# A change to a kernel

A Trainium2 kernel in raw Bass. Each change is traced through the code before it is run; then its result is given, and at the end why.

## The inputs

From the reference program:

~~~python
kernel_name = 'mk_adaln_d1_jaxref_r4_df1b01'
~~~

The reference program's inputs, by name, type and shape:

~~~text
L0_attn_x: float32 [4, 2048, 512]
L0_attn_Wqkv: float32 [1536, 512]
L0_attn_bqkv: float32 [1536]
L0_attn_Wo: float32 [512, 512]
L0_attn_bo: float32 [512]
L0_ffn_gate_weight: float32 [128, 512]
L0_ffn_gate_up_proj: float32 [48, 384, 512]
L0_ffn_down_proj: float32 [48, 512, 192]
L0_ffn_old_to_new: int32 [128]
L0_c: float32 [4, 512]
L0_wmod: float32 [512, 3072]
~~~

## The kernel

This version passes the check below. Parts that the changes do not touch are left out, as marked.

~~~python
from contextlib import ExitStack
import numpy as np
import concourse.bass as bass
from concourse import mybir
F32 = mybir.dt.float32
F32R = mybir.dt.float32r
BF16 = mybir.dt.bfloat16
I32 = mybir.dt.int32
ALU = mybir.AluOpType
ACT = mybir.ActivationFunctionType
AX = mybir.AxisListType
P = 128
NB, T, C, H, HD = 4, 2048, 512, 16, 32
KT = C // P
CH = 512
NCH = T // CH
TPC = CH // P
NT = T // P
GH = P // HD
NG = H // GH
NTOK = NB * T
NOLD, NEW, TOPK = 128, 48, 8
CAP, INTER = 192, 192
HALF = CAP // 2
GATE = C + NEW
ROW = GATE + C
NROW = NTOK + CAP
EPS = 1e-5
SCALE = float(HD) ** -0.5
NEG = -1e30
FLOOR = -104.0
TURN, HELD = 8, 4
BIG = 16384.0
SA, CA1, GA, SB, CB1, GB = range(6)
K_ID, K_NEG = 0, 128
K_I48, K_B16, K_P1, K_BD, K_DUM, K_T4, K_MH = 640, 704, 720, 721, 729, 745, 749
KEPT = 753
K_U, K_ONE, K_MT = KEPT, KEPT + 128, KEPT + 256
NK = 1265
ONE = 1
def constants():
# ... lines 42 to 55 left out
    k[:, K_MH:K_MH + TPC] = -0.5
    return k
def rope_tables():
    d = np.arange(HD // 2, dtype=np.float32)
    theta = np.power(np.float32(10000.0), (-np.power(np.float32(2.0), d) / np.float32(HD)).astype(np.float32)).astype(np.float32)
    pos = np.arange(1, T + 1, dtype=np.float32)
    ang = (theta[:, None] * pos[None, :]).astype(np.float32)
    cos = np.cos(ang).astype(np.float32)
    sin = np.sin(ang).astype(np.float32)
    return (np.tile(np.concatenate([cos, cos]), (GH, 1)),
            np.tile(np.concatenate([-sin, sin]), (GH, 1)))
def plan():
    return [(qb, c, min(CH, (qb + 1) * P - c * CH)) for qb in range(NT) for c in range(qb // TPC + 1)]
TILES = plan()
NTILE = len(TILES)
SHAPES = ((2, 2), (3, 2, 3), (3, 3, 3, 3), (3, 3, 3, 3, 2, 2))
ROUNDS = [(j, tuple(range(sum(shape[:r]), sum(shape[:r + 1])))) for j, shape in enumerate(SHAPES) for r in range(len(shape))]
NR = len(ROUNDS)
NPT, NSM, LAG = 12, 4, 3
N_JOIN = 2 * NCH - 1
NS1 = NS2 = 3
NCK = NCH * NG
def extent(j, k):
    r = max(k - TPC * j, 0)
    first = 0 if (j, k) == (0, 1) else r * P
    return first, (r + 1) * P - first if k >= TPC * j else 0
def tile_at(j, k):
    return 2 * j * (j + 1) + k
FIRST_ROUND = [min(r for r in range(NR) if ROUNDS[r][0] == j) for j in range(NCH)]
LAST_ROUND = [max(r for r in range(NR) if ROUNDS[r][0] == j) for j in range(NCH)]
LAST_USE = {(j, i): r for r, (j, ks) in enumerate(ROUNDS) for i in range(len(ks))}
N_SUM = sum(len(ks) - 1 for _, ks in ROUNDS)
SUMS = [sum(len(ks) - 1 for _, ks in ROUNDS[:r + 1]) for r in range(NR)]
ROUND_OF = {tile_at(j, k): r for r, (j, ks) in enumerate(ROUNDS) for k in ks}
def front():
    def tiles(j):
        return [("max", 0, i) for i in range(NTILE) if TILES[i][0] // TPC == j]
    def parts(j, ct):
        return [("turn", j, ct), ("upper", j, ct), ("lower", j, ct)]
    spread = [[] for _ in range(NCK)]
    spread[3] = tiles(0)
    spread[6], spread[7] = tiles(1)[:4], tiles(1)[4:]
    spread[8] = [("most", 0, 0)]
    spread[9] = [("row", 0, 0), ("negated", 0, 0)]
    for i, step in enumerate(tiles(2)):
        spread[10 + i // 3].append(step)
    spread[14], spread[15] = tiles(3)[:4], tiles(3)[4:8]
    for j in range(NCH - 1):
        spread[NG * j].append(("stat", j + 1))
        spread[NG * j + 1].append(("xhat", j + 1))
        for ct in range(KT):
            spread[NG * j + 2] += parts(j + 1, ct)
    out = []
    for n in range(NCK):
        j, g = divmod(n, NG)
        maxima = [step for step in spread[n] if step[0] == "max"]
        out += [("proj", n, 0)] + maxima[0:1]
        if n:
            out += [("sum", n - 1), ("high", n - 1), ("split", n - 1)]
        out += [("proj", n, 1), ("shuffle", n), ("mul", n, 0), ("mul", n, 1)] + maxima[1:2]
        out += [("vproj", j, g)] + maxima[2:] + [step for step in spread[n] if step[0] != "max"]
    return out + [("sum", NCK - 1), ("high", NCK - 1), ("split", NCK - 1), ("second",)]
FIRST_HALF = sum(qb < NT // 2 for qb, _, _ in TILES)
LAST_CHUNK = sum(qb < NT - TPC for qb, _, _ in TILES) + 8
TILES_FROM = 2
FIRST_TILES_FROM = 4
OUT_AT = (10, 10, 11, 12, 13, 14, 15, 16)
def stream():
    closing = [[] for _ in range(NR * H + 12)]
    beside = [[] for _ in range(NR * H)]
    negated = {}
    for i in range(LAST_CHUNK, NTILE):
        beside[(i - LAST_CHUNK) // 4].append(("max", 0, i))
    beside[2].append(("most", 0, 1))
    beside[3] += [("row", 0, 1), ("negated", 0, 1)]
    for hh in range(1, H):
        late = TILES_FROM if hh > 1 else FIRST_TILES_FROM
        at, span = NR * (hh - 1) + late, NR + 1 - late
        for i in range(NTILE):
            beside[at + i * span // NTILE].append(("max", hh, i))
            if i in (FIRST_HALF - 1, NTILE - 1):
                half, n = int(i >= FIRST_HALF), at + i * span // NTILE
                beside[n + 1].append(("most", hh, half))
                beside[n + 2].insert(0, ("row", hh, half))
                negated[n + 2] = ("negated", hh, half)
    for n, step in negated.items():
        beside[n].insert(2, step)
    for hh in range(H):
        for j in range(NCH):
            n = NR * hh + LAST_ROUND[j] + LAG
            closing[n].append(("copy", hh, j))
            if hh == H - 1 and j < NCH - 1:
                closing[n + 2] += [("join", NG - 1, j), *(("inverse", NG - 1, j, i) for i in range(TPC))]
                closing[n + 3].append(("scale", NG - 1, j))
            elif hh % GH == GH - 1 and hh < H - 1:
                closing[n + 3].append(("join", hh // GH, j))
                for i in range(TPC):
                    closing[n + 3 + i // 2].append(("inverse", hh // GH, j, i))
                closing[n + 5].append(("scale", hh // GH, j))
    last = NR * (H - 1)
    for i, t in enumerate(OUT_AT):
        closing[last + t].append(("out", *divmod(i, TPC)))
        if i == TPC - 1:
            closing[last + t].append(("moments",))
    closing[last + NR].append(("normed",))
    closing[NR * (H - 3)].append(("fold",))
    closing[last - 1].append(("widen", 0))
    closing[last + 5].append(("widen", 1))
    out = []
    for n in range(0, NR * H + 12, 2):
        if n < NR * H:
            here = [divmod(n, NR), divmod(n + 1, NR)]
            tiles = [("score", hh, r, k) for hh, r in here for k in ROUNDS[r][1]]
            aside = beside[n] + beside[n + 1]
            for i in range(max(len(tiles), len(aside))):
                out += tiles[i:i + 1] + aside[i:i + 1]
            out += [("plus", *of) for of in here]
        if 2 <= n < NR * H + 2:
            out += [("value", *divmod(n - 2, NR)), ("value", *divmod(n - 1, NR))]
        out += closing[n] + closing[n + 1]
    return out
NV, NPT_B = NR * H, NTILE * H
def moved(nn):
    return 16 * sum(3 if m % NCH == 0 else 4 for m in range(nn % 2, nn + 1, 2))
STEPS = front() + stream()
USES = [step for step in STEPS if step[0] in ("max", "row")]
EMPTIED = {step: n + 1 for n, step in enumerate(step for step in STEPS if step[0] in ("max", "vproj"))}
FIRST = [step for step in STEPS if step[0] in ("turn", "proj", "vproj")]
N_USE, N_ROW, N_DVE, N_FIRST, N_V = len(USES), 2 * H, len(EMPTIED), len(FIRST), NT
N_QT = N_FIRST - N_V
NFB = 5
def taken_by(step):
    return [use for use in FIRST if use[0] != "vproj"].index(step) + 1
def routing():
    out = [("join", NG - 1, NCH - 1)]
    for j in range(NCH):
# ... lines 192 to 195 left out
        if j:
            out.append(("slot", j - 1))
        else:
            out += [("inverse", NG - 1, NCH - 1, i) for i in range(TPC)] + [("scale", NG - 1, NCH - 1), ("widen", 2)]
        out.append(("gate", j))
        if j and more:
            out += [("out", j + 1, 2), ("out", j + 1, 3)]
        if more:
            out.append(("stat", j + 1))
        if j == 0:
            out.append(("widen", 3))
        out += [("back", j, t) for t in range(TPC)] + [("old", j, 0), ("old", j, 1)]
        if j == NCH - 1:
            out.append(("lead_stat", j))
        out.append(("new", j))
        if j == NCH - 1:
            out.append(("lead_xhat", j))
        if more:
            out.append(("norm", j + 1))
        out.append(("place", j))
    return out + [("lead", NCH - 1), ("slot", NCH - 1)]
TERMS = ((0, 0), (1, 0), (0, 1))
ROUTING = routing()
TURNED = [step for step in ROUTING if step[0] in ("turn", "back", "old", "place")]
N_TURNED = len(TURNED)
def copied(n):
    return sum(step[0] != "place" for step in TURNED[:n])
class Chain:
    def __init__(self, eng, sem, per):
        self.eng, self.sem, self.per = eng, sem, per
    def begin(self, n):
        self.base, self.k = n * self.per, 0
    def link(self, ins, passed=None):
        ins.then_inc(self.sem, 1)
        self.k += 1
        self.eng.wait_ge(self.sem, ONE + self.base + self.k)
        if passed is not None:
            self.eng.sem_inc(passed, 1)
    def end(self):
        assert self.k == self.per, self.k
def adaln_block(nc, x, wqkv, bqk, bv, wo, bo, cT, wmod, gwT, o2n_col, o2n_row, wgu, wdn, cos, sin, kst, out):
    with ExitStack() as ctx:
        sems = []
        def sem(name, bumped=True):
            s = ctx.enter_context(nc.semaphore(name))
            if bumped:
                sems.append(s)
            return s
        def dram(name, shape, dt=F32):
            return nc.dram_tensor(name, shape, dt, kind="Internal").ap()
        modd = dram("modd", [NB, 6 * C])
        otd = dram("otd", [NB, NG, P, T])
        qkd = dram("qkd", [NB, NG, P, 4, T])
        wd = dram("wd", [P, 2, KT, 3, NG * P])
        vd = dram("vd", [NB, P, NT, NG * P])
        table = dram("table", [NROW, ROW])
        idxd = dram("idxd", [NEW * 256], I32)
        at = [0]
        def place(name, shape, dt):
            size = int(np.prod(shape[1:])) * (2 if dt == BF16 else 4)
            t = nc.alloc_sbuf_tensor_at(name, shape, dt, offset=BASE + at[0])
            at[0] += (size + 63) // 64 * 64
            return t
        BASE = (nc.sbuf_base + 63) // 64 * 64
        K = place("consts", [P, KEPT], F32)
# ... lines 261 to 264 left out
        idbf = place("idbf", [P, P], BF16)
        onesv = place("onesv", [P, HD], F32)
        mtbf = place("mtbf", [P, 2 * P], BF16)
        Mold = place("Mold", [P, NEW], F32)
# ... lines 269 to 274 left out
        PHASE = at[0]
        QK = place("QK", [P, 2, 2, T], F32R)
        QK_END = at[0]
        V = place("V", [P, 2, NT, P], F32)
        V_END = at[0]
# ... lines 280 to 282 left out
        OD_AT = at[0]
        od = place("od", [P, 2, CH], F32)
        den = place("den", [P, T], F32)
        OT_AT = at[0]
        ot = place("ot", [P, T], F32)
        FRONT_AT = at[0]
# ... lines 289 to 293 left out
        C_END = at[0]
        cs = place("cs", [P, 2, 2, CH], F32)
        W_AT = at[0]
        W = place("W", [P, 2, KT, 3, NG * P], F32R)
        W_END, at[0] = at[0], W_AT + 4 * KT * 3 * NG * P
# ... lines 299 to 305 left out
        SPARE_AT = at[0]
        vst = [vst0, place("vst1", [P, TPC, NG * P], F32)]
        at[0] = W_AT
# ... lines 309 to 313 left out
        at[0] = OD_AT
# ... lines 315 to 318 left out
        at[0] = QK_END - 8 * T
        hTl = place("hTl", [P, 2, KT, CH], F32R)
        at[0] = QK_END - 8 * T
        hraw = place("hraw", [P, 2, KT, CH], F32)
        assert at[0] <= QK_END
        at[0] = V_END - 4 * NT * P
        st = [st0, place("st1", [P, 4, CH], F32R)]
        assert at[0] <= V_END
        at[0] = PHASE
# ... lines 328 to 338 left out
        at[0] = FRONT_AT
# ... lines 340 to 345 left out
        at[0] = PHASE
# ... lines 347 to 362 left out
        POS_AT = at[0]
        pos = place("pos", [P, TPC, NEW], F32)
        at[0] = POS_AT
# ... lines 366 to 368 left out
        at[0] = SPARE_AT
# ... lines 370 to 378 left out
        at[0] = PHASE
# ... lines 380 to 384 left out
        it = place("it", [HALF, TURN, 2], I32)
        X = place("X", [HALF, HELD, 2, ROW], F32)
        Wg = place("Wg", [P, HELD, KT, 2 * INTER], F32)
        Wd = place("Wd", [HALF, HELD, 2, C], F32)
        XT = place("XT", [P, 2, 2, 2, CAP], F32)
# ... lines 390 to 393 left out
        PS = ctx.enter_context(nc.psum_tensor("PS", [P, 8, 512], F32))
        S1 = [PS[:, 0], PS[:, 1], PS[:, 2]]
        S2 = [PS[:, 3], PS[:, 4], PS[:, 5]]
        O = [PS[:, 6], PS[:, 7]]
        FB = [PS[:, 3 + i] for i in range(NFB)]
# ... lines 399 to 418 left out
        projected = sem("projected")
        valued = sem("valued")
        f_act = sem("f_act")
        h_upper = sem("h_upper")
# ... lines 423 to 434 left out
        ones_set = sem("ones_set")
# ... lines 436 to 452 left out
        o_free = sem("o_free")
        sum_done = sem("sum_done")
        joined = sem("joined")
        o_moved = [sem("o_moved0"), sem("o_moved1")]
# ... lines 457 to 506 left out
        ENGINES = 5
        LOADED = 6 * 16
        def batches(eng):
            with eng.Fori(0, NB - 1) as b:
                yield b
            yield NB - 1
        def last_batch(b):
            return isinstance(b, int)
        def later(ee, u, k):
            return (ee, u + k) if u + k < TURN else (ee + 1, u + k - TURN)
        def per_expert(eng, body):
            with eng.Fori(0, NEW // TURN - 1) as ee:
                for u in range(TURN):
                    body(ee, u, TURN)
            for u in range(TURN):
                body(NEW // TURN - 1, u, TURN - 1 - u)
        def gate_up_banks(u):
            b = 2 + 2 * (u % 2)
            return [PS[0:HALF, b + i, 0:2 * CAP].rearrange("p (k s) -> p k s", k=2) for i in range(2)]
        def wait_apart(eng, sem, value):
            eng.wait_ge(sem, value if sem in (scat, *xg_in) else ONE + value)
            eng.sem_inc(passed, 1)
        def meet(eng, n):
            eng.sem_inc(passed, 1)
            eng.drain().then_inc(phase, 1)
            wait_apart(eng, phase, ENGINES * n)
        block = ctx.enter_context(nc.Block())
        @block.sync
        def _(sp):
# ... lines 536 to 543 left out
            def load_tables(j):
                for i, of in enumerate((cos, sin)):
                    sp.dma_start(cs[:, j % 2, i], of[:, j * CH:(j + 1) * CH]).then_inc(cs_in[j % 2], 16)
            def load_lead(b):
                sp.dma_start(xin[0][:, :, :], x[b, 0].rearrange("(t p) c -> p t c", p=P)).then_inc(x_in[0], 16)
                load_tables(0)
                load_tables(1)
# ... lines 551 to 561 left out
            for b in batches(sp):
                def load_input(j):
                    sp.dma_start(xin[j % 2][:, :, :], x[b, j].rearrange("(t p) c -> p t c", p=P)).then_inc(x_in[j % 2], 16)
                meet(sp, 2 * b + 1)
                load_input(1)
                sp.dma_start(bvg[:, :], bv.rearrange("g p -> (g p)").partition_broadcast(P)).then_inc(bv_in, 16)
                def stack(hh, j, parts):
                    cols = slice(j * CH, (j + 1) * CH)
                    for blk, pair in enumerate((parts[:, 0::2], parts[:, 1:3], parts[:, 0::3])):
                        sp.dma_start(QK[blk * HD:(blk + 1) * HD, hh % 2, :, cols].bitcast(F32), pair).then_inc(qk_in[hh % 2][j], 16)
                def store_parts(n):
                    j, g = divmod(n, NG)
                    wait_apart(sp, q_lo, NCK * b + n + 1)
                    if g == 0:
                        stack(0, j, st[n % 2][0:HD].bitcast(F32))
                    sp.dma_start(qkd[b, g, :, :, j * CH:(j + 1) * CH], st[n % 2][:, :, :].bitcast(F32)).then_inc(st_out[n % 2], 16)
                def store_values(j):
                    own = slice(TPC * j, TPC * (j + 1))
                    wait_apart(sp, s1_dve, N_DVE * b + EMPTIED["vproj", j, TPC - 1])
                    sp.dma_start(vd[b, :, own, :], vst[j % 2][:, :, :]).then_inc(v_out[j % 2], 16)
                    sp.dma_start(V[:, 0, own, :], vst[j % 2][:, :, 0:P]).then_inc(v_out[j % 2], 16)
                def load_values(g):
                    if g >= 2:
                        wait_apart(sp, pv_done, NV * b + NR * GH * (g - 1))
                    sp.dma_start(V[:, g % 2], vd[b, :, :, g * P:(g + 1) * P]).then_inc(v_in[g % 2], 16)
                def move(hh, j):
                    nn = NCH * hh + j
                    own, cols = slice(hh % GH * HD, (hh % GH + 1) * HD), slice(j * CH, (j + 1) * CH)
                    if hh % GH == 0:
                        wait_apart(sp, ot_out[j], 16 * ((NG - 1) * b + hh // GH))
                    wait_apart(sp, o_free, NCH * H * b + nn + 1)
                    for slot_of, whole in enumerate((ot, o1, o2, den)):
                        if j or slot_of != 2:
                            sp.dma_start(whole[own, cols], od[slot_of * HD:(slot_of + 1) * HD, nn % 2]).then_inc(o_moved[nn % 2], 16)
                def max_row(hh, half):
                    wait_apart(sp, mt_ready, 2 * (H * b + hh) + half + 1)
                    sp.dma_start(QK[3 * HD:3 * HD + 1, hh % 2, 0, half * (T // 2):(half + 1) * (T // 2)].bitcast(F32),
                                 mT[:, half].bitcast(F32)).then_inc(mrow_in[half], 16)
                def output_weights():
                    sp.dma_start(wot[:, :, :], wo).then_inc(rows_in, 16)
                    sp.dma_start(gwt[:, :, :], gwT).then_inc(rows_in, 16)
                    sp.dma_start(rows[:, 0], modd[b, GA * C:(GA + 1) * C].partition_broadcast(P)).then_inc(rows_in, 16)
                    sp.dma_start(rows[:, 1], bo.partition_broadcast(P)).then_inc(rows_in, 16)
                def store_group(g, chunks):
                    for j in chunks:
                        wait_apart(sp, ot_ready[j], NG * b + g + 1)
                        cols = slice(j * CH, (j + 1) * CH)
                        sp.dma_start(otd[b, g, :, cols], ot[:, cols]).then_inc(ot_out[j], 16)
                def load_attention(j):
                    wait_apart(sp, ot_out[j], 16 * (NG - 1) * (b + 1))
                    for g in range(NG - 1):
                        sp.dma_start(otc[:, j % 2, g], otd[b, g, :, j * CH:(j + 1) * CH]).then_inc(y_in[j % 2], 16)
                def load_tokens(j):
                    sp.dma_start(xc[:, j % 2], x[b, j].rearrange("(t p) c -> p t c", p=P)).then_inc(c_in[j % 2], 16)
                def store_tokens(j):
                    ci = NCH * b + j
                    wait_apart(sp, y_used, TPC * (ci + 1))
                    sp.dma_start(out[bass.ds(ci * CH, CH), :].rearrange("(t p) c -> p t c", p=P), x1[:, j % 2]).then_inc(x1_out[j % 2], 16)
                for n in range(NCK):
                    j, g = divmod(n, NG)
                    if g == 1 and j + 2 < NCH:
                        load_input(j + 2)
                    if g == 1 and 0 < j < NCH - 1:
                        wait_apart(sp, rope_mul, 2 * (NCK * b + NG * j))
                        load_tables(j + 1)
                    if n == NG * 2 + 2:
                        max_row(0, 0)
                    if g == 0 and j > 0:
                        store_values(j - 1)
                    store_parts(n)
                store_values(NCH - 1)
                for i in range(2):
                    wait_apart(sp, st_out[i], 16 * (NCK // 2) * (b + 1))
                    wait_apart(sp, v_out[i], 32 * (NCH // 2) * (b + 1))
                for hh in range(1, H + 1):
                    g, h = divmod(hh, GH)
                    if hh >= 2:
                        wait_apart(sp, s2_ready, NPT_B * b + NTILE * (hh - 1))
                    if hh < H:
                        for j in range(NCH):
                            stack(hh, j, qkd[b, g, h * HD:(h + 1) * HD, :, j * CH:(j + 1) * CH])
                    max_row(hh - 1, 1)
                    if hh >= 2:
                        move(hh - 2, NCH - 1)
                    move(hh - 1, 0)
                    if hh == H - 1:
                        for j in range(2):
                            load_attention(j)
                            load_tokens(j)
                    if h == 0 and g == NG - 1:
                        output_weights()
                    at = b * T + (hh - 1) * P
                    sp.dma_start(table[bass.ds(at, P), GATE:ROW], modd[b, GB * C:(GB + 1) * C].partition_broadcast(P)).then_inc(gb_out, 16)
                    if h == 1 and hh > 1:
                        store_group(g - 1, range(1, NCH - 1))
                    move(hh - 1, 1)
                    if hh < H:
                        max_row(hh, 0)
                    if h == 1 and hh > 1:
                        store_group(g - 1, range(NCH - 1, NCH))
                    move(hh - 1, 2)
                    if h == 1 and g + 1 < NG:
                        load_values(g + 1)
                    if h == 0 and g < NG:
                        store_group(g - 1, range(1))
                store_tokens(0)
# ... lines 668 to 671 left out
                def store_rows(j):
                    ci = NCH * b + j
                    wait_apart(sp, u_act, copied(N_TURNED) * b + copied(TURNED.index(("back", j, TPC - 1)) + 1))
                    sp.dma_start(table[bass.ds(ci * CH, CH), 0:C].rearrange("(t p) c -> p t c", p=P), h2[:, :, :]).then_inc(h2_out, 16)
                    wait_apart(sp, n_sb, ci + 1)
                    sp.dma_start(table[bass.ds(ci * CH, CH), C:GATE].rearrange("(t p) c -> p t c", p=P), gN[:, :, :]).then_inc(g_out, 16)
# ... lines 678 to 696 left out
            def weights_of(ee, u):
                sp.dma_start(Wg[:, u % HELD], wgu[TURN * ee + u]).then_inc(we_in[u % HELD], 16)
                sp.dma_start(Wd[:, u % HELD], wdn[TURN * ee + u]).then_inc(we_in[u % HELD], 16)
            def list_of(ee, u):
                here = idxd[bass.ds(ee * (256 * TURN), 256 * TURN)].rearrange("(a e b) -> e a b", e=8, b=16)[u, 0:CAP // 16]
                for f in range(2):
                    own = slice(f * HALF // 16, (f + 1) * HALF // 16)
                    sp.dma_start(it[:, u, f:f + 1], here[own].rearrange("a (b o) -> a b o", o=1),
                                 allow_slow_non_contiguous=True).then_inc(it_in[u], 16)
# ... lines 706 to 713 left out
            def ahead_of(ee, u, follow):
                if follow >= HELD - 1:
                    wait_apart(sp, d_ps, 2 * (TURN * ee + u))
                    weights_of(*later(ee, u, HELD - 1))
                if follow >= HELD:
                    wait_apart(sp, landed, TURN * ee + u)
                    ee, u = later(ee, u, HELD)
                    list_of(ee, u)
            per_expert(sp, ahead_of)
        @block.gpsimd
        def _(pool):
# ... lines 725 to 731 left out
            def power(b, j):
                pool.wait_ge(var_ready, ONE + NCH * b + j + 1)
                nc.gpsimd.tensor_tensor(rsA[:, :], rsA[:, :], K[:, K_MH:K_MH + TPC], ALU.pow).then_inc(rs_done, 1)
            def lower(b, j, ct):
                pool.wait_ge(h_upper, ONE + KT * (NCH * b + j) + ct + 1)
                nc.gpsimd.tensor_tensor(hTl[:, j % 2, ct], hraw[:, j % 2, ct], hTu[:, j % 2, ct], ALU.subtract).then_inc(h_lower, 1)
# ... lines 738 to 740 left out
            for b in batches(pool):
                meet(pool, 2 * b + 1)
                nc.gpsimd.memset(QK[3 * HD:3 * HD + 1, 0, 1, :].bitcast(F32), 1.0).then_inc(ones_set, 1)
                wait_apart(pool, ones_set, 3 * b + 1)
                nc.gpsimd.memset(part[:, :, :], -3e38).then_inc(ones_set, 1)
                def widen(j):
                    if j < 2:
                        pool.wait_ge(gabo, ONE + b + 1)
                        pool.wait_ge(c_in[j % 2], ONE + 32 * b + 16)
                    else:
                        pool.wait_ge(c_in[j % 2], ONE + 32 * (b + 1))
                    nc.gpsimd.tensor_tensor(xc[:, j % 2], xc[:, j % 2], rows[:, 1:2].broadcast_to([P, TPC, C]), ALU.add).then_inc(xg_ready, 1)
                def join(g, j):
                    nn = NCH * (GH * g + GH - 1) + j
                    cols = slice(j * CH, (j + 1) * CH)
                    pool.wait_ge(o_moved[nn % 2], ONE + moved(NCH * H - 2 + nn % 2) * b + moved(nn))
                    nc.gpsimd.tensor_tensor(ot[:, cols], ot[:, cols], o1[:, cols], ALU.add).then_inc(joined, 1)
                    if j:
                        pool.wait_ge(joined, ONE + N_JOIN * (NG * b + g) + 2 * j)
                        nc.gpsimd.tensor_tensor(ot[:, cols], ot[:, cols], o2[:, cols], ALU.add).then_inc(joined, 1)
                def scale(g, j):
                    cols = slice(j * CH, (j + 1) * CH)
                    pool.wait_ge(joined, ONE + N_JOIN * (NG * b + g) + 2 * j + 1)
                    pool.wait_ge(den_inv, ONE + TPC * (NCK * b + NCH * g + j + 1))
                    nc.gpsimd.tensor_tensor(ot[:, cols], ot[:, cols], den[:, cols], ALU.mult).then_inc(ot_ready[j], 1)
                def spread_of(j):
                    pool.wait_ge(varC_ready, ONE + NCH * b + j + 1)
                    nc.gpsimd.tensor_tensor(rsC[:, :], rsC[:, :], K[:, K_MH:K_MH + TPC], ALU.pow).then_inc(rsC_done, 1)
                for step in STEPS:
                    kind = step[0]
                    if kind == "stat":
                        power(b, step[1])
                    elif kind == "lower":
                        lower(b, *step[1:])
                    elif kind == "second":
                        for i in range(2):
                            wait_apart(pool, st_out[i], 16 * (NCK // 2) * (b + 1))
                        wait_apart(pool, valued, N_V * (b + 1))
                        wait_apart(pool, rope_mul, 2 * NCK * (b + 1))
                        nc.gpsimd.memset(QK[3 * HD:3 * HD + 1, 1, 1, :].bitcast(F32), 1.0).then_inc(ones_set, 1)
                        wait_apart(pool, ones_set, 3 * b + 3)
                    elif kind == "mul":
                        _, n, i = step
                        j = n // NG
                        chunk = NCK * b + n
                        table_of = cs[:, j % 2, i:i + 1].broadcast_to([P, 2, CH])
                        if n % NG == 0 and i == 0:
                            pool.wait_ge(cs_in[j % 2], ONE + 32 * (NCH // 2 * b + j // 2 + 1))
                        if i == 0:
                            pool.wait_ge(f_act, ONE + N_QT * b + taken_by(("proj", n, 1)))
                            if n >= 2:
                                pool.wait_ge(q_lo, ONE + chunk - 1)
                            nc.gpsimd.tensor_tensor(t1[:, n % 2], qraw[:, n % 2], table_of, ALU.mult).then_inc(rope_mul, 1)
                        else:
                            pool.wait_ge(q_shuf, ONE + chunk + 1)
                            nc.gpsimd.tensor_tensor(qs[:, :, :], qs[:, :, :], table_of, ALU.mult).then_inc(rope_mul, 1)
                    elif kind == "fold":
                        pool.wait_ge(rows_in, ONE + 64 * (b + 1))
                        nc.gpsimd.tensor_tensor(rows[:, 1], rows[:, 0], rows[:, 1], ALU.mult).then_inc(gabo, 1)
                        for k in range(KT):
                            nc.gpsimd.tensor_tensor(wot[:, k], wot[:, k], rows[:, 0], ALU.mult).then_inc(wo_gated, 1)
                    elif kind == "widen":
                        widen(step[1])
                    elif kind == "plus":
# ... lines 805 to 811 left out
                        for i in range(1, len(ks)):
                            first, _ = extent(j, ks[i])
                            total = Sm[:, at % NSM, first:CH]
                            if i == 2:
                                pool.wait_ge(sum_done, ONE + N_SUM * H * b + N_SUM * hh + SUMS[r] - 1)
                            nc.gpsimd.tensor_tensor(total, of[0][:, first:CH] if i == 1 else total, of[i][:, first:CH], ALU.add).then_inc(sum_done, 1)
                    elif kind == "join":
                        join(*step[1:])
# ... lines 820 to 839 left out
            def gather(ee, u):
                wait_apart(pool, it_in[u], 32 * (ee + 1))
                k = u % HELD
                for f in range(2):
                    pool.indirect_dma_start(X[:, k, f, :], None, table[:, :],
                                            bass.IndirectOffsetOnAxis(ap=it[:, u, f:f + 1], axis=0)).then_inc(xg_in[k], 16)
            def serve(ee, u, follow):
                e = TURN * ee + u
                for f in range(2):
                    wait_apart(pool, z_ready, 2 * e + f + 1)
                    pool.indirect_dma_start(out[:, :], bass.IndirectOffsetOnAxis(ap=it[:, u, f:f + 1], axis=0),
                                            z[:, u % HELD, f, :], None, compute_op=ALU.add).then_inc(scat, 16)
                if follow >= HELD:
                    gather(*later(ee, u, HELD))
                wait_apart(pool, scat, 32 * TURN * ee + 32 * u + 32)
                pool.sem_inc(landed, 1)
# ... lines 856 to 860 left out
        def _(act):
# ... lines 862 to 867 left out
            def lead_parts(b):
                act.wait_ge(modb_set, ONE + b + 1)
                for ct in range(KT):
                    act.wait_ge(turned, ONE + KT * NCH * b + ct + 1)
                    nc.scalar.activation(hraw[:, 0, ct], PS[:, ct % 2], ACT.Identity,
                                         bias=modb[:, ct:ct + 1], scale=modb[:, KT + ct:KT + ct + 1]).then_inc(led, 1)
                    act.wait_ge(led, ONE + KT * b + ct + 1)
                    nc.scalar.activation(hTu[:, 0, ct], hraw[:, 0, ct], ACT.Copy).then_inc(h_upper, 1)
            lead_parts(0)
            for b in batches(act):
                meet(act, 2 * b + 1)
                def norm(j):
                    ci = NCH * b + j
                    act.wait_ge(nm_ready, ONE + ci + 1)
                    act.wait_ge(u_ready, ONE + N_TURNED * b + (TURNED.index(("turn", j - 1, KT - 1)) + 1 if j else 0))
                    for t in range(TPC):
                        nc.scalar.activation(xn[:, t, :], x1[:, j % 2, t, :], ACT.Identity, bias=nmC[:, t:t + 1], scale=rsC[:, t:t + 1]).then_inc(xn_ready, 1)
                n0 = 0
                for step in STEPS:
# ... lines 887 to 897 left out
                    elif kind == "proj":
                        _, n, i = step
                        act.wait_ge(projected, ONE + 2 * NCK * b + 2 * n + i + 1)
                        if n:
                            act.wait_ge(rope_mul, ONE + 2 * (NCK * b + n - 1))
                        nc.scalar.activation(qraw[:, n % 2, i], FB[n0 % NFB], ACT.Identity, bias=bqg[:, n % NG, i:i + 1]).then_inc(f_act, 1)
                        n0 += 1
                    elif kind == "vproj":
                        n0 += 1
                    elif kind == "high":
                        n = step[1]
                        j, g = divmod(n, NG)
                        act.wait_ge(rope_add, ONE + NCK * b + n + 1)
                        act.wait_ge(st_out[n % 2], ONE + 16 * (NCK // 2 * b + n // 2))
                        if g == 2:
                            act.wait_ge(qk_in[0][j], ONE + 48 * (H // 2 * b + 1))
                        nc.scalar.activation(st[n % 2][:, 0::2], t1[:, n % 2], ACT.Copy).then_inc(q_hi, 1)
                    elif kind == "copy":
# ... lines 916 to 920 left out
                        if nn == 0:
                            act.wait_ge(q_lo, ONE + NCK * (b + 1))
                        nc.scalar.activation(od[:, nn % 2], O[j % 2], ACT.Copy).then_inc(o_free, 1)
                    elif kind == "score":
# ... lines 925 to 973 left out
            def xt_copy(ee, u):
                e = TURN * ee + u
                for i in range(2):
                    act.wait_ge(xt_ps, ONE + 2 * e + i + 1)
                    nc.scalar.activation(XT[:, u % 2, i], PS[:, i, 0:2 * CAP].rearrange("p (k s) -> p k s", k=2), ACT.Copy).then_inc(xt_sb, 1)
            def exp_gate(ee, u):
                e = TURN * ee + u
                act.wait_ge(gu_ps, ONE + 2 * e + 1)
                act.wait_ge(h_ready, ONE + e)
                nc.scalar.activation(e1[:, u % 2], gate_up_banks(u)[0], ACT.Exp, scale=-1.0).then_inc(e_ready, 1)
            def expert(ee, u, follow):
                if follow >= 1:
                    exp_gate(*later(ee, u, 1))
                if follow >= 2:
                    xt_copy(*later(ee, u, 2))
# ... lines 989 to 993 left out
        def _(pe):
# ... lines 995 to 1005 left out
            def lead_turns(b):
                pe.wait_ge(xhat_ready, ONE + TPC * (NCH * b + 1))
                for ct in range(KT):
                    if ct >= 2:
                        pe.wait_ge(led, ONE + KT * b + ct - 1)
                    for t in range(TPC):
                        last = nc.tensor.transpose(PS[:, ct % 2, t * P:(t + 1) * P], xin[0][:, t, ct * P:(ct + 1) * P], ident)
                    last.then_inc(turned, 1)
            lead_turns(0)
            for b in batches(pe):
                meet(pe, 2 * b + 1)
                def rows_out(j, t):
                    if j == 0 and t == 0:
                        pe.wait_ge(wo_gated, ONE + KT * (b + 1))
                        pe.wait_ge(mt_ready, ONE + N_ROW * (b + 1))
                    if t == 0:
                        pe.wait_ge(y_in[j % 2], ONE + 48 * (2 * b + j // 2 + 1))
                        pe.wait_ge(ot_ready[j], ONE + NG * (b + 1))
                    pe.wait_ge(y_used, ONE + TPC * NCH * b + max(TPC * j + t - 1, 0))
                    for k in range(KT):
                        rows_of = otc[:, j % 2, k, t * P:(t + 1) * P] if k < NG - 1 else ot[:, j * CH + t * P:j * CH + (t + 1) * P]
                        last = mm(PS[:, t % 2], rows_of, wot[:, k, :], start=k == 0, stop=k == KT - 1)
                    last.then_inc(y_ps, 1)
                n0, n1 = 0, 0
                for step in STEPS:
# ... lines 1031 to 1055 left out
                    elif kind == "proj":
                        _, n, i = step
                        j, g = divmod(n, NG)
                        if n == 0 and i == 0:
                            pe.wait_ge(w_lower, ONE + 1)
# ... lines 1061 to 1068 left out
                    elif kind == "vproj":
                        _, j, t = step
                        for k in range(KT):
                            for w, h in TERMS:
                                last = mm(bank, (hTu, hTl)[h][:, j % 2, k, t * P:(t + 1) * P], W[:, w, k, 2],
                                          start=(k, w, h) == (0, *TERMS[0]), stop=(k, w, h) == (KT - 1, *TERMS[-1]))
                        last.then_inc(valued, 1)
                    elif kind == "max":
                        _, hh, i = step
                        qb, c, w = TILES[i]
                        if qb % TPC == 0 and c == 0:
                            pe.wait_ge(qk_in[hh % 2][qb // TPC], ONE + 48 * (H // 2 * b + hh // 2 + 1))
                        mm(s1[:, 0:w], QK[0:3 * HD, hh % 2, 0, qb * P:(qb + 1) * P], QK[0:3 * HD, hh % 2, 1, c * CH:c * CH + w],
                           start=True, stop=True).then_inc(s1_ready, 1)
                    elif kind == "row":
# ... lines 1084 to 1086 left out
                    elif kind == "score":
# ... lines 1088 to 1099 left out
                        if t >= NS2:
                            pe.wait_ge(exp_done, ONE + NPT_B * b + t - NS2 + 1)
                        last = mm(S2[t % NS2][:, first:CH], QK[0:3 * HD + 1, hh % 2, 1, k * P:(k + 1) * P],
                                  QK[0:3 * HD + 1, hh % 2, 0, j * CH + first:(j + 1) * CH], start=True, stop=masked == 0)
                        if masked:
                            last = mm(S2[t % NS2][:, first:first + masked], idbf[:, :], mtbf[:, 2 * P - masked:2 * P], start=False, stop=True)
                        last.then_inc(s2_ready, 1)
                    elif kind == "value":
                        _, hh, r = step
                        j, ks = ROUNDS[r]
                        g, h, at, nn = hh // GH, hh % GH, NR * hh + r, NCH * hh + j
                        pe.wait_ge(sum_done, ONE + N_SUM * H * b + N_SUM * hh + SUMS[r])
                        if hh == 0:
                            c = ks[-1] // TPC
# ... lines 1114 to 1121 left out
                        for i, k in enumerate(ks):
                            mm(O[j % 2][i * HD:(i + 1) * HD, firsts[i]:CH], V[:, g % 2, k, h * HD:(h + 1) * HD], of[i][:, firsts[i]:CH],
                               start=begins, stop=r == LAST_USE[j, i])
                        if firsts[1] > firsts[0]:
                            mm(O[j % 2][3 * HD:P, firsts[0]:firsts[1]], onesv[:, :], of[0][:, firsts[0]:firsts[1]], start=begins, stop=False)
                        mm(O[j % 2][3 * HD:P, firsts[1]:CH], onesv[:, :], Sm[:, at % NSM, firsts[1]:CH], start=begins, stop=r == LAST_ROUND[j]).then_inc(pv_done, 1)
                    elif kind == "out":
                        rows_out(*step[1:])
# ... lines 1130 to 1199 left out
            def turn(ee, u):
                e = TURN * ee + u
                pe.wait_ge(xg_in[u % HELD], 32 * (TURN // HELD * ee + u // HELD + 1))
                pe.wait_ge(xt_sb, ONE + 2 * e)
                for i in range(2):
                    for kk in range(2):
                        for f in range(2):
                            ct = 2 * i + kk
                            last = nc.tensor.transpose(PS[:, i, kk * CAP + f * HALF:kk * CAP + (f + 1) * HALF],
                                                       X[:, u % HELD, f, ct * P:(ct + 1) * P], K[0:HALF, K_ID:K_ID + HALF])
                    last.then_inc(xt_ps, 1)
            def gate_up(ee, u):
                e = TURN * ee + u
                pe.wait_ge(xt_sb, ONE + 2 * e + 2)
                pe.wait_ge(we_in[u % HELD], ONE + 32 * (TURN // HELD * ee + u // HELD + 1))
                banks = gate_up_banks(u)
                for i in range(2):
                    for q in range(2):
                        for k in range(KT):
                            o = (2 * i + q) * HALF
                            last = mm(banks[i][:, q, :], Wg[:, u % HELD, k, o:o + HALF], XT[:, u % 2, k // 2, k % 2, :],
                                      start=k == 0, stop=k == KT - 1)
                    last.then_inc(gu_ps, 1)
            def down(ee, u):
                e = TURN * ee + u
                pe.wait_ge(h_ready, ONE + e + 1)
                pe.wait_ge(z_ready, ONE + 2 * e)
                for f in range(2):
                    for q in range(2):
                        last = mm(PS[0:HALF, 6 + f, :], hb[:, u % 2, q, f * HALF:(f + 1) * HALF], Wd[:, u % HELD, q, :], start=q == 0, stop=q == 1)
                    last.then_inc(d_ps, 1)
            def expert(ee, u, follow):
                if follow >= 1:
                    gate_up(*later(ee, u, 1))
                if follow >= 2:
                    turn(*later(ee, u, 2))
                down(ee, u)
# ... lines 1237 to 1241 left out
        def _(dve):
# ... lines 1243 to 1252 left out
            v.tensor_copy(idbf[:, :], K[:, K_ID:K_ID + P])
            v.tensor_copy(onesv[:, :], kset[:, K_ONE - KEPT:K_ONE - KEPT + HD])
            v.tensor_copy(mtbf[:, :], kset[:, K_MT - KEPT:K_MT - KEPT + 2 * P])
            v.tensor_copy(tcol[:, :], K[:, K_T4:K_T4 + TPC])
# ... lines 1257 to 1283 left out
            def spreads(b, j):
                ci = NCH * b + j
                a.begin(ci)
                dve.wait_ge(x_in[j % 2], ONE + 32 * b + 16 * (j // 2) + 16)
                for t in range(TPC):
                    last = v.bn_stats(stA[:, t, :], xin[j % 2][:, t, :])
                a.link(last, passed)
                for t in range(TPC):
                    last = v.bn_aggr(mvA[:, t, :], stA[:, t, :])
                a.link(last)
                v.tensor_scalar(rsA[:, :], mvA[:, :, 1], EPS, None, ALU.add).then_inc(var_ready, 1)
                a.end()
            def normalised(b, j):
                own = xin[j % 2]
                dve.wait_ge(rs_done, ONE + NCH * b + j + 1)
                for t in range(TPC):
                    v.tensor_scalar(own[:, t, :], own[:, t, :], mvA[:, t, 0:1], rsA[:, t:t + 1], ALU.subtract, ALU.mult).then_inc(xhat_ready, 1)
            def shifts(b):
                v.tensor_copy(modb[:, 0:2 * KT], modc[:, b, 0:2 * KT]).then_inc(modb_set, 1)
# ... lines 1303 to 1305 left out
            for b in batches(dve):
                meet(dve, 2 * b + 1)
                v.tensor_copy(modb[:, 2 * KT:4 * KT], modc[:, b, 2 * KT:4 * KT])
                def residual(j, t):
                    ci = NCH * b + j
                    if j == 0 and t == 0:
                        dve.wait_ge(s2_ready, ONE + NPT_B * b + NTILE * (H - 1))
                    if t == 0:
                        dve.wait_ge(xg_ready, ONE + ci + 1)
                        dve.wait_ge(x1_out[j % 2], ONE + 32 * b + 16 * (j // 2))
                    dve.wait_ge(y_ps, ONE + TPC * ci + t + 1)
                    v.tensor_tensor(x1[:, j % 2, t, :], PS[:, t % 2], xc[:, j % 2, t, :], ALU.add).then_inc(y_used, 1)
                    wait_apart(dve, y_used, TPC * ci + t + 1)
                    v.bn_stats(stC[:, t, :], x1[:, j % 2, t, :]).then_inc(st_done, 1)
                def moments(j):
                    ci = NCH * b + j
                    wait_apart(dve, st_done, TPC * (ci + 1))
                    for t in range(TPC):
                        last = v.bn_aggr(mvC[:, t, :], stC[:, t, :])
                    last.then_inc(ag_done, 1)
                    dve.wait_ge(ag_done, ONE + ci + 1)
                    dve.wait_ge(xn_ready, ONE + TPC * ci)
                    v.tensor_scalar(rsC[:, :], mvC[:, :, 1], EPS, None, ALU.add).then_inc(varC_ready, 1)
                def shift(j):
                    ci = NCH * b + j
                    dve.wait_ge(rsC_done, ONE + ci + 1)
                    v.scalar_tensor_tensor(nmC[:, :], mvC[:, :, 0], -1.0, rsC[:, :], ALU.mult, ALU.mult).then_inc(nm_ready, 1)
                def inverse(g, j, i):
                    cols = slice(j * CH + i * P, j * CH + (i + 1) * P)
                    nn = NCH * (GH * g + GH - 1) + j
                    dve.wait_ge(o_moved[nn % 2], ONE + moved(NCH * H - 2 + nn % 2) * b + moved(nn))
                    v.reciprocal(den[:, cols], den[:, cols]).then_inc(den_inv, 1)
                swap = list(range(HD // 2, HD)) + list(range(HD // 2))
                n0, n1 = 0, 0
                for step in STEPS:
# ... lines 1341 to 1347 left out
                    elif kind == "vproj":
                        _, j, t = step
                        dve.wait_ge(valued, ONE + N_V * b + TPC * j + t + 1)
                        if j == 0 and t == 0:
                            dve.wait_ge(bv_in, ONE + 16 * (b + 1))
# ... lines 1353 to 1356 left out
                    elif kind == "shuffle":
                        n = step[1]
                        dve.wait_ge(rope_add, ONE + NCK * b + n)
                        wait_apart(dve, f_act, N_QT * b + taken_by(("proj", n, 1)))
                        v.stream_shuffle(qs[:, :, :], qraw[:, n % 2], swap).then_inc(q_shuf, 1)
                    elif kind == "sum":
                        n = step[1]
                        dve.wait_ge(rope_mul, ONE + 2 * (NCK * b + n + 1))
                        v.tensor_tensor(t1[:, n % 2], t1[:, n % 2], qs[:, :, :], ALU.add).then_inc(rope_add, 1)
                    elif kind == "split":
                        n = step[1]
                        dve.wait_ge(q_hi, ONE + NCK * b + n + 1)
                        dve.wait_ge(rope_add, ONE + NCK * b + n + 1)
                        v.tensor_tensor(st[n % 2][:, 1::2], t1[:, n % 2], st[n % 2][:, 0::2], ALU.subtract).then_inc(q_lo, 1)
                    elif kind == "max":
# ... lines 1372 to 1427 left out
                def renumbered(j):
                    ci = NCH * b + j
                    dve.wait_ge(n_ps, ONE + ci + 1)
                    dve.wait_ge(g_out, ONE + 16 * ci)
                    if j == 0:
                        dve.wait_ge(ot_ready[NCH - 1], ONE + NG * (b + 1))
                    pn = PS[:, 4, 0:TPC * 96].rearrange("p (t v e) -> p t v e", t=TPC, v=2)
                    v.tensor_tensor(gN[:, :, :], pn[:, :, 0, :], gs[:, :].unsqueeze(2).broadcast_to([P, TPC, NEW]), ALU.mult)
                    v.tensor_copy(mN[:, :, :], pn[:, :, 1, :]).then_inc(n_sb, 1)
# ... lines 1437 to 1471 left out
                def collect(j):
                    ci = NCH * b + j
                    if j < NCH - 1:
                        return
                    dve.wait_ge(r_ps, ONE + ci + 1)
                    v.tensor_tensor(Racc[:, :, :].rearrange("p (b g) c -> p b (g c)", g=2), Racc[:, :, :].rearrange("p (b g) c -> p b (g c)", g=2),
                                    PS[:, 5:8], ALU.add).then_inc(r_sb, 1)
                    dve.wait_ge(r_sb, ONE + b + 1)
# ... lines 1480 to 1520 left out
            def hidden(ee, u):
                e = TURN * ee + u
                ch.begin(e)
                g2, u2 = gate_up_banks(u)
                t = e1[:, u % 2]
                dve.wait_ge(e_ready, ONE + e + 1)
                ch.link(v.tensor_scalar(t, t, 1.0, None, ALU.add))
                ch.link(v.reciprocal(t, t))
                ch.link(v.tensor_tensor(t, t, g2, ALU.mult))
                dve.wait_ge(gu_ps, ONE + 2 * e + 2)
                v.tensor_tensor(hb[:, u % 2], t, u2, ALU.mult).then_inc(h_ready, 1)
                ch.end()
            def scaled(ee, u):
                e = TURN * ee + u
                k = u % HELD
                dve.wait_ge(xg_in[k], 32 * (TURN // HELD * ee + u // HELD + 1))
                v.tensor_copy(wv[:, u % 2, :], X[:, k, :, bass.ds(C + TURN * ee + u, 1)].rearrange("p f o -> p (f o)")).then_inc(wv_ready, 1)
                dve.wait_ge(wv_ready, ONE + e + 1)
                dve.wait_ge(landed, ONE + e)
                for f in range(2):
                    dve.wait_ge(d_ps, ONE + 2 * e + f + 1)
                    v.scalar_tensor_tensor(z[:, k, f, :], PS[0:HALF, 6 + f, :], wv[:, u % 2, f:f + 1], X[:, k, f, GATE:ROW], ALU.mult, ALU.mult).then_inc(z_ready, 1)
            def expert(ee, u, follow):
                if follow >= 1:
                    hidden(*later(ee, u, 1))
                scaled(ee, u)
            hidden(0, 0)
            per_expert(dve, expert)
_INS = ("x", "wqkv", "bqk", "bv", "wo", "bo", "cT", "wmod", "gwT", "o2n_col", "o2n_row", "wgu", "wdn", "cos", "sin", "kst")
def laid_out(L0_attn_x, L0_attn_Wqkv, L0_attn_bqkv, L0_attn_Wo, L0_attn_bo, L0_ffn_gate_weight, L0_ffn_gate_up_proj,
             L0_ffn_down_proj, L0_ffn_old_to_new, L0_c, L0_wmod):
    def rows_first(w, n):
        return w.reshape(-1, P, n).transpose(1, 0, 2)
# ... lines 1554 to 1575 left out
def kernel(**inputs):
    from concourse import bacc
    from concourse.bass_utils import run_bass_kernel_spmd
    nc = bacc.Bacc("TRN2", target_bir_lowering=False, num_devices=1)
    arrays = laid_out(**inputs)
    args = [nc.dram_tensor(n, arrays[n].shape, mybir.dt.from_np(arrays[n].dtype), kind="ExternalInput").ap() for n in _INS]
    out = nc.dram_tensor("out", (NROW, C), F32, kind="ExternalOutput").ap()
    adaln_block(nc, *args, out)
    r = run_bass_kernel_spmd(nc, [arrays], core_ids=[0])
    return r.results[0]["out"][:NTOK].reshape(NB, T, C)
~~~

## The check

Each version is built for the chip and then run in the instruction-level simulator with its race detector on. The run must end, and the outputs must be finite and agree with the reference within bounds. A version can fail by a data race, a semaphore race, a deadlock, NaN or inf, wrong values, a read of memory that it has not written, or a refusal by the build. The simulator fills memory that was never written with NaN and refuses most reads of bytes that still belong to an earlier tile.

## Change 1, to the kernel above

~~~diff
--- before.py
+++ after.py
@@ -114,11 +114,12 @@
             out += [("sum", n - 1), ("high", n - 1), ("split", n - 1)]
         out += [("proj", n, 1), ("shuffle", n), ("mul", n, 0), ("mul", n, 1)] + maxima[1:2]
         out += [("vproj", j, g)] + maxima[2:] + [step for step in spread[n] if step[0] != "max"]
-    return out + [("sum", NCK - 1), ("high", NCK - 1), ("split", NCK - 1), ("second",)]
+    return out
 FIRST_HALF = sum(qb < NT // 2 for qb, _, _ in TILES)
 LAST_CHUNK = sum(qb < NT - TPC for qb, _, _ in TILES) + 8
 TILES_FROM = 2
 FIRST_TILES_FROM = 4
+SECOND_AT = 9
 OUT_AT = (10, 10, 11, 12, 13, 14, 15, 16)
 def stream():
     closing = [[] for _ in range(NR * H + 12)]
@@ -158,6 +159,8 @@
         if i == TPC - 1:
             closing[last + t].append(("moments",))
     closing[last + NR].append(("normed",))
+    closing[3] = [("sum", NCK - 1), ("high", NCK - 1), ("split", NCK - 1)] + closing[3]
+    closing[SECOND_AT].append(("second",))
     closing[NR * (H - 3)].append(("fold",))
     closing[last - 1].append(("widen", 0))
     closing[last + 5].append(("widen", 1))
@@ -617,6 +620,10 @@
                     ci = NCH * b + j
                     wait_apart(sp, y_used, TPC * (ci + 1))
                     sp.dma_start(out[bass.ds(ci * CH, CH), :].rearrange("(t p) c -> p t c", p=P), x1[:, j % 2]).then_inc(x1_out[j % 2], 16)
+                def load_stack(hh):
+                    g, h = divmod(hh, GH)
+                    for j in range(NCH):
+                        stack(hh, j, qkd[b, g, h * HD:(h + 1) * HD, :, j * CH:(j + 1) * CH])
                 for n in range(NCK):
                     j, g = divmod(n, NG)
                     if g == 1 and j + 2 < NCH:
@@ -628,8 +635,12 @@
                         max_row(0, 0)
                     if g == 0 and j > 0:
                         store_values(j - 1)
+                    if n == NCK - 1:
+                        wait_apart(sp, valued, N_V * (b + 1))
+                        load_stack(1)
                     store_parts(n)
                 store_values(NCH - 1)
+                max_row(0, 1)
                 for i in range(2):
                     wait_apart(sp, st_out[i], 16 * (NCK // 2) * (b + 1))
                     wait_apart(sp, v_out[i], 32 * (NCH // 2) * (b + 1))
@@ -637,10 +648,10 @@
                     g, h = divmod(hh, GH)
                     if hh >= 2:
                         wait_apart(sp, s2_ready, NPT_B * b + NTILE * (hh - 1))
-                    if hh < H:
-                        for j in range(NCH):
-                            stack(hh, j, qkd[b, g, h * HD:(h + 1) * HD, :, j * CH:(j + 1) * CH])
-                    max_row(hh - 1, 1)
+                    if 2 <= hh < H:
+                        load_stack(hh)
+                    if hh >= 2:
+                        max_row(hh - 1, 1)
                     if hh >= 2:
                         move(hh - 2, NCH - 1)
                     move(hh - 1, 0)
@@ -777,6 +788,7 @@
                             wait_apart(pool, st_out[i], 16 * (NCK // 2) * (b + 1))
                         wait_apart(pool, valued, N_V * (b + 1))
                         wait_apart(pool, rope_mul, 2 * NCK * (b + 1))
+                        wait_apart(pool, sum_done, N_SUM * H * b + SUMS[SECOND_AT])
                         nc.gpsimd.memset(QK[3 * HD:3 * HD + 1, 1, 1, :].bitcast(F32), 1.0).then_inc(ones_set, 1)
                         wait_apart(pool, ones_set, 3 * b + 3)
                     elif kind == "mul":
~~~

### Trace

1. The hunks, in order.
- front() loses its tail: sum, high and split of n=15, and ("second",).
- SECOND_AT = 9 is new.
- closing[3] gets the n=15 trio in front, and closing[9] gets ("second",).
- Sync gains load_stack(hh): QK[0:96, hh%2], qkd, qk_in.
- At n = NCK-1 Sync waits on `valued` and loads stack 1. max_row(0,1) moves in front of the st_out/v_out waits.
- The hh loop loads stacks only for 2 <= hh < H, and max_row(hh-1,1) only for hh >= 2.
- GpSimd's "second" gains a wait on sum_done.

2. Numbers. NCK=16, N_V=16. SHAPES gives r0–1 for j=0, r2–4 for j=1, r5–8 for j=2, r9–14 for j=3, so NR=15. The sums per round are 1,1,2,1,2,2,2,2,2,2,2,2,2,1,1, so N_SUM=25 and SUMS[9]=17. The stream goes in pairs, with closing[n]+closing[n+1] at a pair's end. The trio therefore comes after scores 0–3 and values 0,1 of head 0, and "second" after the pluses of rounds 8 and 9. LAST_ROUND[0]=1 puts ("copy",0,0) in closing[4], behind the trio.

3. Does load_stack(1) read qkd before it is stored? It reads rows 32:64 of group 0, stored by n=0,4,8,12, all on st_out[0]. The old wait for the full st_out now comes later. Before n=15 Sync has passed store_parts(14): `wait_apart(sp, q_lo, NCK * b + n + 1)`, 15 for b=0. The 15th q_lo is split(14), behind q_hi of high(14). High(14) waited `act.wait_ge(st_out[n % 2], ONE + 16 * (NCK // 2 * b + n // 2))`, or 16*7: stores 0,2,...,12. Store 14 cannot have been issued, so only those seven meet it. The full count means the data has landed, as the Trainium skill's DMA page states. For b=2 it is 16*(16+7), the same relation. Groups 1–3 are not read here, so the loose stores 13 and 14 do no harm.

4. Does load_stack(1) overwrite live bytes? QK is 32 KiB per partition and slot 1 is the last 8*T = 16 KiB. hTl (2*4*512*4 = 16 KiB) and hraw lie on exactly those bytes. Readers of hTl are the proj and vproj matmuls; the last is vproj(3,3), the 16th `valued`, at the end of front(). The skill's TensorE page has matmuls complete in program order, so `wait_apart(sp, valued, N_V * (b + 1))` covers them all. Lower and upper of chunk 3 are earlier, at NG*2+2 = 10, and feed those matmuls. st1 lies in V's slot 1, not in QK. Closed by that wait.

5. Can the `valued` wait hang? vproj(3,3) needs its bank emptied, chunk 3 turned, and the max tiles of chunk 3 that stand ahead of it. Those need stack(0,3), issued in store_parts(12). Step n=15 of front() also holds sum, high and split of 14; store 12 is issued, so high(14) passes. The values' staging for j=3 would need at most store_values(1), issued at n=8. Nothing here needs store 15, whose split is now in the stream.

6. Can the stream reach split(15)? Rounds 0–3 have 2+2+3+2 = 9 score tiles against NPT=12, and four sums against NSM=4. Values 0 and 1 use V chunk 0, stored at n=4. High(15) waits st_out[1] for store 13, already issued. VectorE meets the maxima, row(0,1) and negated(0,1) before sum(15); maxima need only TensorE. Then `act.wait_ge(q_lo, ONE + NCK * (b + 1))` in copy(0,0) follows high(15) on ScalarE, and split(15) follows without needing the copy. No cycle.

7. Sync afterwards: store_parts(15), store_values(3), max_row(0,1) on mt_ready 2, then the totals. Row(0,1) precedes split(15) on VectorE, so mt_ready comes in any case. Values of j=3 begin with round 9, in the pair n=10, after store_values(3) can go. max_row(0,1) uses mrow_in[1] and the later max_row(1,0) mrow_in[0], the same per-semaphore sequence as before.

8. Front buffers living longer. t1, qs and qraw must now survive scores 0–3. The first copy into od still waits q_lo 16; the moves into ot and den come after Sync's own q_lo 16. st1 shares V slot 1, first refilled by load_values(1) after the st_out totals. Is an exp output laid over cs, qs or qraw? High(15), formerly ahead of every exp on ScalarE, ordered those reads through rope_add. The layout at `at[0] = FRONT_AT` and the score waits are left out. t1[1] and st0 were never protected by high(15), so they need another guard or other bytes. For cs, qs and qraw the printed lines give neither a conflict nor a proof. This stays open.

9. "second" late: who needs the ones in partition 96 of slot 1? Maxima of head 1 (from beside[4]) read `QK[0:3 * HD, ...]`, without that row. Scores of head 1 begin at stream place 15, in the pair n=14. TensorE has by then run value(0,10) and value(0,11) in the pair n=12, each waiting sum_done above 17. GpSimd issues those pluses after the memset and `wait_apart(pool, ones_set, 3 * b + 3)`. So the order holds whatever the unseen score waits are.

10. The new sum_done wait: GpSimd has issued exactly 17 in this batch (25*16*b + 17), the value asked for. It is its own increments only, so it ends. Its st_out wait needs store 15, which Sync issues after step 6. Sync's following moves need o_free from copies, and nothing that "second" waits for waits back on it.

11. qk_in[1][j] for head 1: three DMAs of 16 each, met by `48 * (H // 2 * b + hh // 2 + 1)`. The next loads on that slot, head 3, are behind s2_ready at hh=3 as before. max_row(1,0) writes partition 96, plane 0; the memset writes plane 1, so they are disjoint. Hidden counters keyed on max, vproj, proj and turn keep their order, since the moved kinds are none of these.

12. Weighing: no printed line gives a failure. The riskiest new access is stack 1 landing on hTl's bytes and reading qkd early; the `valued` wait and high(14)'s st_out wait close it. The remaining doubt is the unseen placement of the exp outputs against cs and the rope buffers, which would be a data race. The forecast is a pass.

Verdict before the run: it passes the check (chance of passing: 75 in 100).

### Result

The version passed the check. It also gave the right result on a Trainium2 chip.

## Why change 1 passed

A near version failed with a data race:

~~~text
RaceCondition: Serialization hazard (Pool instruction with Q7 core 6 writing SBUF partitions 96-111 then Pool instruction with Q7 core 0 writing SBUF partitions 96-111): the earlier instruction is Pool instruction #83 and engine Pool is only synchronized with Pool instructions through #82 when the current instruction issues; two Q7 cores both reading, or both writing, the same 16 SBUF partitions at the same time can corrupt data and hang the Pool engine (seen on trn2 hardware). Make the Pool engine wait for the earlier instruction's completion before it issues the current one.
Earlier instruction:
[cut]
~~~

From that version to this one:

~~~diff
--- before.py
+++ after.py
@@ -120,4 +120,5 @@
 TILES_FROM = 2
 FIRST_TILES_FROM = 4
+SECOND_AT = 9
 OUT_AT = (10, 10, 11, 12, 13, 14, 15, 16)
 def stream():
@@ -160,5 +161,5 @@
     closing[last + NR].append(("normed",))
     closing[3] = [("sum", NCK - 1), ("high", NCK - 1), ("split", NCK - 1)] + closing[3]
-    closing[9].append(("second",))
+    closing[SECOND_AT].append(("second",))
     closing[NR * (H - 3)].append(("fold",))
     closing[last - 1].append(("widen", 0))
@@ -788,4 +789,5 @@
                         wait_apart(pool, valued, N_V * (b + 1))
                         wait_apart(pool, rope_mul, 2 * NCK * (b + 1))
+                        wait_apart(pool, sum_done, N_SUM * H * b + SUMS[SECOND_AT])
                         nc.gpsimd.memset(QK[3 * HD:3 * HD + 1, 1, 1, :].bitcast(F32), 1.0).then_inc(ones_set, 1)
                         wait_apart(pool, ones_set, 3 * b + 3)
~~~

The easiest place to break is `("second",)` in `closing[9]`. It now follows GpSimd's adds into `Sm`, which cover all 128 partitions from partition 0, so core 6 writes 96-111. The memset starts at partition 96 (`3 * HD`), and cores count from an operand's start, so core 0 writes there. Both cores write SBUF partitions 96-111. The rule is in the message: the earlier Pool instruction must be complete first. The Trainium skill's GPSIMD page adds that consecutive Pool instructions are no barrier between cores.

The `i == 2` wait asks for `SUMS[r] - 1`, which is 16 of `SUMS[9]` = 17 in round 9. The last add therefore stays open, matching "#83 … only synchronized … through #82". The message names only cores and partitions, but the one wait that the passing version adds brings in no other Pool instruction, so #83 is this add. The added `wait_apart(pool, sum_done, N_SUM * H * b + SUMS[SECOND_AT])` waits for exactly that add. Nothing else in the diff shown changes the order, since `SECOND_AT` is 9.

In the kernel before the change, "second" followed the rotary muls directly, and `wait_apart(pool, rope_mul, 2 * NCK * (b + 1))` covered the last. After the memset, `wait_apart(pool, ones_set, 3 * b + 3)` holds back the next adds. The near version on a chip: not run.

The trace in hindsight. The forecast was right. Steps 3 and 4 closed the early load of stack 1, but no step asked why the wait on `sum_done` exists. Step 10 counted its 17 correctly and tested it only for a hang, never for the add and memset sharing partitions 96-111.

Step 6 is loose in "four sums against NSM=4": rounds 0 to 3 make 1+1+2+1 = 5 adds in step 2's sense, into four `Sm` slots, one a round, and the slots are what NSM bounds. Its conclusion stands.

Step 8 rested on the left-out layout and score waits and stayed open; the simulator run reported no race over the rope buffers, and the one chip run gave right values.

To carry over. When a GpSimd instruction whose operand starts at a nonzero partition is moved behind other GpSimd instructions, check that a wait covers the completion of the very last one before it, since different Q7 cores may touch the same 16 partitions.
